# A change to a kernel

A Trainium2 kernel in Tile for eight cores. Each change is traced through the code before it is run; then its result is given, and at the end why.

## The inputs

From the reference program:

~~~python
kernel_name = 'mk_macaron_d1_jaxref_r8_d86179'
~~~

The reference program's inputs, by name, type and shape, before any split over the cores:

~~~text
L0_attn_x: bfloat16 [2, 1024, 128]
L0_attn_W_kv_down: bfloat16 [128, 128]
L0_attn_W_k_up: bfloat16 [128, 128]
L0_attn_W_v_up: bfloat16 [128, 128]
L0_attn_W_q: bfloat16 [128, 128]
L0_attn_W_q_rope: bfloat16 [128, 32]
L0_attn_W_k_rope: bfloat16 [128, 32]
L0_attn_W_o: bfloat16 [128, 128]
L0_ffn_gate_weight: bfloat16 [32, 128]
L0_ffn_gate_up_proj: bfloat16 [32, 192, 128]
L0_ffn_down_proj: bfloat16 [32, 128, 96]
~~~

## The kernel

This version passes the check below. Parts that the changes do not touch are left out, as marked.

~~~python
import numpy as np
import ml_dtypes
import concourse.bass as bass
from concourse import mybir
BF = mybir.dt.bfloat16
F = mybir.dt.float32
I32 = mybir.dt.int32
H = mybir.dt.float16
ACT = mybir.ActivationFunctionType
OP = mybir.AluOpType
AX = mybir.AxisListType
GROUPS = [list(range(8))]
P = 128
SCALE = 1.0 / float(np.sqrt(40.0))
BIG = -30000.0
SAFE = 60.0
EPS = 1e-5
def input_shard_spec():
    c = ("core_a", "core_b", "hbm")
    return {"L0_ffn_gate_up_proj": (c, None, None), "L0_ffn_down_proj": (c, None, None)}
def _tables():
    inv = 1.0 / 10000.0 ** (np.arange(0, 32, 2, dtype=np.float32) / 32)
# ... lines 23 to 26 left out
    il = np.arange(16)
# ... lines 28 to 55 left out
def ln(nc, wk, x, xn, epst, mhalf):
    st = wk.tile([P, 6], F, name="ln_st")
    mv = wk.tile([P, 2], F, name="ln_mv")
    rs = wk.tile([P, 1], F, name="ln_rs")
    nc.vector.bn_stats(out=st[:], in_=x)
    nc.vector.bn_aggr(out=mv[:], in_=st[:])
    nc.gpsimd.tensor_scalar(out=rs[:], in0=mv[:, 1:2], scalar1=EPS, scalar2=None, op0=OP.add)
    nc.gpsimd.tensor_tensor(out=rs[:], in0=rs[:], in1=mhalf, op=OP.pow)
    nc.vector.tensor_scalar(out=xn, in0=x, scalar1=mv[:, 0:1], scalar2=rs[:], op0=OP.subtract, op1=OP.mult)
def load(tc, s, ins, cp):
    nc = tc.nc
    pcf_h, pcb_h, cb_h = [nc.inline_tensor(a, name=n) for a, n in zip(_tables(), ("t_pcf", "t_pcb", "t_cb"))]
    s.xb = cp.tile([P, 2, P], BF, name="xb")
    s.cb = cp.tile([P, 276], BF, name="cb")
    s.pcf = cp.tile([P, 264], F, name="pcf")
    s.pcb = cp.tile([P, P], BF, name="pcb")
    s.gw = cp.tile([32, P], BF, name="gw")
    s.wg = cp.tile([P, 2, 3, P], BF, name="wg")
    s.dn = cp.tile([P, 4, 96], BF, name="dn")
    s.wd = cp.tile([P, P], BF, name="wd")
    s.up = cp.tile([P, 288], BF, name="up")
    s.wq = cp.tile([P, P], BF, name="wq")
    s.wqr = cp.tile([P, 32], BF, name="wqr")
    s.wop = cp.tile([P, 4, P], BF, name="wop")
    gu = ins["L0_ffn_gate_up_proj"]
    for g, eng in enumerate((nc.scalar, nc.sync)):
        eng.dma_start(out=s.wg[:, g, :, :], in_=gu[:, g * 96:(g + 1) * 96, :].rearrange("e (kj s) d -> e kj s d", s=3))
    pid = nc.sync.partition_id()
    nc.sync.dma_start(out=s.xb[:], in_=ins["L0_attn_x"].rearrange("b (i c) d -> i b c d", c=8)[:, :, bass.ds(pid, 1), :])
    s.warm = cp.tile([P, 1], F, name="warm")
    s.cf = cp.tile([P, P], F, name="cf")
    nc.vector.memset(s.warm[:], 0.0)
    nc.scalar.activation(out=s.warm[:], in_=s.warm[:], func=ACT.Silu)
# ... lines 89 to 99 left out
    s.mhalf = cp.tile([P, 1], F, name="mhalf")
# ... lines 101 to 103 left out
    s.idt = cp.tile([P, P], BF, name="idt")
    nc.vector.tensor_copy(out=s.idt[:], in_=s.cf[:])
    s.one = cp.tile([P, P], BF, name="one")
    nc.vector.memset(s.one[:], 1.0)
    nc.vector.memset(s.wop[:].rearrange("p a b -> p (a b)").bitcast(F), 0.0)
    s.idb = s.idt[:]
    s.onesb = s.one[:]
    s.ub = s.cb[:, 0:128]
# ... lines 112 to 114 left out
def load_late(tc, ins, s):
    wo = ins["L0_attn_W_o"].rearrange("(g h r) d -> h r g d", h=4, r=8)
    for h in range(4):
        tc.nc.sync.dma_start(out=s.wop[h * 32:h * 32 + 8, :, :], in_=wo[h])
def bcast(tc, dst, src, pat, view=None, stream=None):
    with tc.collective(replica_groups=GROUPS, shared_outs=[dst], sems=1, stream=stream) as cc:
        (recv,) = cc.sems
        n = cc.remote_dma_broadcast_einops(dst if view is None else view, src, remote_sem=recv, repeat=pat)
        cc.wait_inc(recv, n, acquire=[dst])
def route_local(nc, s, wk, ps, xnt32, mask, em, rec):
    pl = ps.tile([P, 32], F, tag="misc", name="pl")
    nc.tensor.matmul(pl[:], lhsT=xnt32, rhs=s.gt[:], start=True, stop=True)
    lg = wk.tile([P, 32], F, name="lg")
    m8 = wk.tile([P, 8], F, name="m8")
    rep = wk.tile([P, 32], F, name="rep")
    sm = wk.tile([P, 1], F, name="sm")
# ... lines 131 to 134 left out
    nm = wk.tile([P, 1], F, name="nm")
    th = wk.tile([P, 32], F, name="th")
    td = wk.tile([P, 32], F, name="td")
# ... lines 138 to 145 left out
def route_global(nc, s, wk, ps, mall, b, em, wexp):
    pp = ps.tile([P, 32], F, tag="misc", name="pp")
    seq = [(s.lm[:, r, :], mall(r, b)) for r in range(8)]
    if b:
        seq += [(s.onesb, mall(r, 0)) for r in range(8)]
    for k, (a, m) in enumerate(seq):
        nc.tensor.matmul(pp[:], lhsT=a, rhs=m, start=(k == 0), stop=(k == len(seq) - 1))
    wkx = wk.tile([P, 32, 4], H, name="wkx")
    nc.vector.scalar_tensor_tensor(out=wkx[:], in0=pp[:, :, None].to_broadcast([P, 32, 4]), scalar=127.5, in1=em[:, :, None].to_broadcast([P, 32, 4]), op0=OP.is_lt, op1=OP.mult)
    pe = ps.tile([P, P], F, tag="misc", name="pe")
    nc.tensor.matmul(pe[:], lhsT=wkx[:].rearrange("p e k -> p (e k)"), rhs=s.idb, start=True, stop=True)
    nc.scalar.copy(out=wexp, in_=pe[:])
def chunk_w(s, gu, j):
    return s.wt[:].rearrange("p r f -> p (r f)")[:, bass.ds(gu * 24 + j, P, step=48)]
def general(tc, s, outs):
    nc = tc.nc
    with tc.sbuf_pool(name="g_c", bufs=1) as gp, tc.sbuf_pool(name="g_w", bufs=2) as wk, tc.psum_pool(name="g_ps", bufs=2) as ps:
        xt = gp.tile([P, 2, P], F, name="g_x")
        nc.vector.tensor_copy(out=xt[:], in_=s.xb[:])
        def lnt(b, xnt, xnt32=None):
            xn = wk.tile([P, P], F, name="g_xn")
            ln(nc, wk, xt[:, b, :], xn[:], None, s.mhalf[:])
            pt = ps.tile([P, P], F, tag="misc", name="g_pt")
            nc.tensor.transpose(pt[:], xn[:], s.cf[:])
            nc.scalar.copy(out=xnt, in_=pt[:])
            if xnt32 is not None:
                nc.vector.tensor_copy(out=xnt32, in_=pt[:])
        def moe():
            mask = gp.tile([P, 2, 32], BF, name="g_mask")
            mall = gp.tile([P, 8, 2, 32], BF, name="g_mall")
            em = gp.tile([P, 2, 32], F, name="g_em")
            rec = gp.tile([P, 2], F, name="g_rec")
            xnt = gp.tile([P, 2, P], H, name="g_xnt")
            for b in range(2):
                x32 = wk.tile([P, P], F, name="g_x32")
# ... lines 181 to 183 left out
            for b in range(2):
                wexp = wk.tile([P, P], H, name="g_wexp")
                route_global(nc, s, wk, ps, lambda r, bb: mall[:, r, bb, :], b, em[:, b, :], wexp[:])
                hw = wk.tile([P, 24, P], BF, name="g_hw")
                for j in range(24):
                    pgu = ps.tile([P, 2, P], F, tag="misc", name="g_pgu")
                    for gu in range(2):
                        nc.tensor.matmul(pgu[:, gu, :], lhsT=chunk_w(s, gu, j), rhs=xnt[:, b, :], start=True, stop=True)
                    sg = wk.tile([P, P], BF, name="g_sg")
                    h = wk.tile([P, P], BF, name="g_h")
# ... lines 194 to 196 left out
                po = ps.tile([P, P], F, tag="misc", name="g_po")
# ... lines 198 to 200 left out
        def attn():
            iv = gp.tile([P, 8, P], F, name="g_iv")
            cv = gp.tile([P, 1], F, name="g_cv")
# ... lines 204 to 206 left out
            kl = gp.tile([P, 2, 2, P], H, name="g_kl")
            ql = gp.tile([P, 2, 2, P], H, name="g_ql")
            vl = gp.tile([P, 2, P], H, name="g_vl")
            ka = gp.tile([P, 8, 2, 2, P], H, name="g_ka")
            va = gp.tile([P, 8, 2, P], H, name="g_va")
            for b in range(2):
                xnt = wk.tile([P, P], H, name="g_xa")
                lnt(b, xnt[:])
                for base, dst in ((0, kl), (3, ql)):
                    pk = ps.tile([P, 3, P], F, tag="misc", name="g_pk")
                    for a in range(3):
                        nc.tensor.matmul(pk[:, a, :], lhsT=s.wkq[:, base + a, :], rhs=xnt[:], start=(a == 0), stop=(a == 2), skip_group_check=True)
                    ms = wk.tile([P, P], F, name="g_ms")
                    nk = wk.tile([P, 2, P], F, name="g_nk")
# ... lines 221 to 223 left out
                pv = ps.tile([P, P], F, tag="misc", name="g_pv")
# ... lines 225 to 228 left out
            for b in range(2):
                at = wk.tile([P, 16, 32], BF, name="g_at")
                nc.vector.memset(at[:], 0.0)
                for h in range(16):
                    g, h4 = h // 4, h % 4
                    a, r0 = g // 2, (g % 2) * 64
                    qh = wk.tile([P, P], H, name="g_qh")
                    nc.vector.tensor_mul(qh[r0:r0 + 64], ql[r0:r0 + 64, b, a, :], s.mq[r0:r0 + 64, h4:h4 + 1].to_broadcast([64, P]))
                    sc = wk.tile([P, 8, P], F, name="g_sc")
                    for c4 in range(2):
                        pq = ps.tile([P, 4, P], F, tag="misc", name="g_pq")
                        nc.tensor.matmul(pq[:], lhsT=qh[r0:r0 + 64], rhs=ka[r0:r0 + 64, c4 * 4:c4 * 4 + 4, b, a, :], start=True, stop=True)
                        nc.vector.tensor_add(sc[:, c4 * 4:c4 * 4 + 4, :], pq[:], iv[:, c4 * 4:c4 * 4 + 4, :])
                    mx = wk.tile([P, 1], F, name="g_mx")
                    nc.vector.tensor_reduce(out=mx[:], in_=sc[:], axis=AX.XY, op=OP.max)
                    nc.vector.tensor_scalar(out=mx[:], in0=mx[:], scalar1=-1.0, scalar2=None, op0=OP.mult)
                    w = wk.tile([P, 8, P], BF, name="g_w")
                    sm = wk.tile([P, 1], F, name="g_sm")
                    nc.scalar.activation(out=w[:], in_=sc[:], func=ACT.Exp, scale=1.0, bias=mx[:], accum_out=sm[:])
                    pw = ps.tile([P, 8, P], BF, tag="misc", name="g_pw")
                    for c in range(8):
                        nc.tensor.transpose(pw[:, c, :], w[:, c, :], s.idb)
                    wt = wk.tile([P, 8, P], BF, name="g_wt")
                    nc.vector.tensor_copy(out=wt[:], in_=pw[:])
                    po = ps.tile([P, 8], F, tag="misc", name="g_pav")
# ... lines 254 to 257 left out
                pa = ps.tile([P, 4, P], BF, tag="misc", name="g_pa")
                for g in range(4):
                    nc.tensor.transpose(pa[:, g, :], at[:, 4 * g:4 * g + 4, :].rearrange("p a b -> p (a b)"), s.idb)
                att = wk.tile([P, 4, P], BF, name="g_att")
                nc.vector.tensor_copy(out=att[:], in_=pa[:])
                po2 = ps.tile([P, P], F, tag="misc", name="g_po2")
# ... lines 264 to 269 left out
        for b in range(2):
            fb = wk.tile([P, P], BF, name="g_fb")
            fa = gp.tile([P, 8, P], BF, name=f"g_fa{b}")
            nc.vector.tensor_copy(out=fb[:], in_=xt[:, b, :])
            bcast(tc, fa[:], fb[:], "R p d -> S p R d")
            nc.sync.dma_start(out=outs[0][b].rearrange("(i c) d -> i c d", c=8), in_=fa[:])
def route_local(nc, s, wk, ps, xnt32, mask, em, rec):
    softmax, fin = route_mask(nc, s, wk, ps, xnt32, mask)
    softmax()
    fin(em, rec)
def route_mask(nc, s, wk, ps, xnt32, mask):
    pl = ps.tile([P, 32], F, tag="misc", name="pl")
    nc.tensor.matmul(pl[:], lhsT=xnt32, rhs=s.gt[:], start=True, stop=True)
    m8 = wk.tile([P, 8], F, name="m8")
    lg = wk.tile([P, 32], F, name="lg")
    rep = wk.tile([P, 32], F, name="rep")
    nc.vector.max(out=m8[:], in_=pl[:])
    nc.vector.tensor_copy(out=lg[:], in_=pl[:])
    nc.vector.match_replace(out=rep[:], in_to_replace=m8[:], in_values=lg[:], imm_value=-3.0e38)
    nc.vector.tensor_tensor(out=mask, in0=rep[:], in1=lg[:], op=OP.not_equal)
    nm = wk.tile([P, 1], F, name="nm")
    th = wk.tile([P, 32], F, name="th")
    nc.vector.tensor_scalar(out=nm[:], in0=m8[:, 0:1], scalar1=-0.5, scalar2=None, op0=OP.mult)
    def softmax():
        nc.scalar.activation(out=th[:], in_=lg[:], func=ACT.Tanh, scale=0.5, bias=nm[:])
    def fin(em, rec):
        td = wk.tile([P, 32], F, name="td")
        sm = wk.tile([P, 1], F, name="sm")
        nc.vector.tensor_scalar(out=td[:], in0=th[:], scalar1=-1.0, scalar2=1.0, op0=OP.mult, op1=OP.add)
        nc.vector.reciprocal(out=td[:], in_=td[:])
        nc.vector.scalar_tensor_tensor(out=td[:], in0=th[:], scalar=1.0, in1=td[:], op0=OP.add, op1=OP.mult)
        nc.vector.scalar_tensor_tensor(out=em, in0=td[:], scalar=1.0, in1=mask, op0=OP.mult, op1=OP.mult, accum_out=sm[:])
        nc.vector.reciprocal(out=rec, in_=sm[:])
    return softmax, fin
def route_select(nc, s, wk, mall, b):
    ms = wk.tile([P, 8, 32], BF, name="msel")
    nc.vector.tensor_mul(ms[:], mall(slice(0, 8), b), s.ltx[:])
    return ms
def route_count(nc, s, wk, ps, mall, b, em, ms):
    pp = ps.tile([P, 32], F, tag="misc", name="pp")
    seq = [(s.ub, mall(r, b)) for r in range(8)]
    if b:
        seq += [(s.onesb, mall(r, 0)) for r in range(8)]
    seq += [(s.idb, ms[:, r, :]) for r in range(8)]
    for k, (a, m) in enumerate(seq):
        nc.tensor.matmul(pp[:], lhsT=a, rhs=m, start=(k == 0), stop=(k == len(seq) - 1))
    wkx = wk.tile([P, 32, 4], H, name="wkx")
    nc.vector.scalar_tensor_tensor(out=wkx[:], in0=pp[:, :, None].to_broadcast([P, 32, 4]), scalar=127.5, in1=em[:, :, None].to_broadcast([P, 32, 4]), op0=OP.is_lt, op1=OP.mult)
    return wkx
def route_expand(nc, s, ps, wkx, wexp):
    pe = ps.tile([P, P], F, tag="misc", name="pe")
    nc.tensor.matmul(pe[:], lhsT=wkx[:].rearrange("p e k -> p (e k)"), rhs=s.idb, start=True, stop=True)
    nc.scalar.copy(out=wexp, in_=pe[:])
def route_global(nc, s, wk, ps, mall, b, em, wexp):
    wkx = route_count(nc, s, wk, ps, mall, b, em, route_select(nc, s, wk, mall, b))
    route_expand(nc, s, ps, wkx, wexp)
def chunk_w(s, gu, j):
    return s.wt[j // 8][:].rearrange("p r f -> p (r f)")[:, bass.ds(gu * 8 + j % 8, P, step=16)]
def chunk_d(s, j):
    return s.dt[:, (j % 8) * 3 + j // 8, :]
def rope_k(nc, wk, cs, n, m, out):
    ms = wk.tile([P, P], H, name="ms")
    nk = wk.tile([P, 2, P], H, name="nk")
    nc.vector.tensor_mul(ms[:], m, cs[:, 1, :])
    nc.vector.tensor_mul(nk[:], n, cs[:, 0:1, :].to_broadcast([P, 2, P]))
    for a in range(2):
        nc.vector.tensor_add(out(a), nk[:, a, :].rearrange("p (kb il) -> p kb il", il=16), ms[:].rearrange("p (kb il) -> p kb il", il=16))
def rope_q(nc, wk, cs, n, m, out):
    mq = wk.tile([P, P], H, name="mq")
    nq = wk.tile([P, 2, P], H, name="nq")
    nc.vector.tensor_mul(mq[:], m, cs[:, 1, :])
    nc.vector.tensor_mul(nq[:], n, cs[:, 0:1, :].to_broadcast([P, 2, P]))
    nc.vector.tensor_add(out, nq[:], mq[:, None, :].to_broadcast([P, 2, P]))
class Attention:
    def __init__(self, nc, tc, s, cp, wk, ps, cc, b, sems):
        self.nc, self.tc, self.s, self.wk, self.ps, self.cc, self.b = nc, tc, s, wk, ps, cc, b
        self.kl = cp.tile([P, 2, P], H, name=f"kl{b}")
        self.vl = cp.tile([P, P], H, name=f"vl{b}")
        self.ql = cp.tile([P, 2, P], H, name=f"ql{b}")
        self.qblk = cp.tile([P, 2, 4, P], H, name=f"qblk{b}")
        self.kall = [cp.tile([P, 8, P], H, name=f"kall{b}{a}") for a in range(2)]
        self.vall = cp.tile([P, 8, P], H, name=f"vall{b}")
        self.vaug = cp.tile([P, 8, 16, 32], H, name=f"vaug{b}")
        self.st = cp.tile([P, 4], F, name=f"st{b}")
        self.ns = 3 if b else 1
        self.sall = cp.tile([P, 8, self.ns], F, name=f"sall{b}")
        self.smx = cp.tile([P, self.ns], F, name=f"smx{b}")
        self.sct = cp.tile([P, 1], F, name=f"sct{b}")
        self.sems = sems
        self.tiles = []
# ... lines 360 to 363 left out
        self.av = None
        self.live = {}
    def dsts(self):
        return [t[:] for t in (*self.kall, self.vall, self.sall)]
    def kview(self, a):
        return self.kl[:, a, :].rearrange("p (il kb) -> p kb il", kb=8)
    def send_k(self, a):
        gather(self.cc, self.sems[a], self.kall[a][:], self.kl[:, a, :], "R p f -> S p R f")
    def send_v(self):
        gather(self.cc, self.sems[2], self.vall[:], self.vl[:].rearrange_multi_partition("(kb il) d -> kb il d", il=16), "R kb il d -> S R il kb d",
               view=self.vall[:].rearrange_multi_partition("(r il) kb d -> r il kb d", il=16))
    def norms(self, k, eng):
        nc = self.nc
        src = (self.kl, self.ql)[k]
        sq = self.wk.tile([P, 2, P], BF, name="sq")
        eng.tensor_mul(sq[:], src[:], src[:])
        pn = self.ps.tile([P, 2, P], F, tag="misc", name="pn")
        nc.tensor.matmul(pn[:], lhsT=self.s.onesb, rhs=sq[:], start=True, stop=True)
        return pn
    def largest(self, k, pn):
        k = self.ns if k else 0
        self.nc.vector.tensor_reduce(out=self.st[:, k:k + 1], in_=pn[:], axis=AX.XY, op=OP.max)
    def send_stats(self):
        gather(self.cc, self.sems[3], self.sall[:], self.st[:, 0:self.ns], "R p f -> S p R f")
    def spread_q(self):
        for a in range(2):
            self.nc.vector.tensor_mul(self.qblk[:, a].rearrange("p h (x t) -> p h x t", t=32), self.ql[:, a, :].rearrange("p (x t) -> p x t", t=32)[:, None].to_broadcast([P, 4, 4, 32]),
                                      self.s.mqx.rearrange("p (h t) -> p h t", t=32)[:, :, None, :].to_broadcast([P, 4, 4, 32]))
    def bound(self):
        nc = self.nc
        nc.vector.tensor_reduce(out=self.smx[:], in_=self.sall[:].rearrange("p r f -> p f r"), axis=AX.X, op=OP.max)
        nc.vector.tensor_scalar(out=self.sct[:], in0=self.smx[:, 0:1], scalar1=self.st[:, self.ns:self.ns + 1], scalar2=SAFE * SAFE, op0=OP.mult, op1=OP.is_le)
    def fill_v(self):
        for half in range(2):
            self.nc.gpsimd.tensor_copy(out=self.vaug[:, 4 * half:4 * half + 4, :, 0:8], in_=self.vall[:, 4 * half:4 * half + 4, :].rearrange("p k (h r) -> p k h r", r=8))
    def scores(self, n):
        nc, s = self.nc, self.s
        sc = self.ps.tile([P, 2, 512], F, tag="sc", name="sc", bufs=2)
        wt = self.wk.tile([P, 2, 512], BF, name="wt", bufs=3)
        lay, off = [], 0
        for kb, a in self.tiles[n]:
            nq = P - 16 * kb
            lay.append((kb, a, off, nq))
            off += 4 * nq
        for k, (kb, a, off, nq) in enumerate(lay):
            for gp in range(2):
                r = slice(64 * gp, 64 * gp + 64)
                o = sc[:, gp, off:off + 4 * nq].rearrange("p (h q) -> p h q", h=4)
                nc.tensor.matmul(o, lhsT=self.kall[a][:].rearrange("p r f -> p (r f)")[r, bass.ds(kb, P, step=8)], rhs=self.qblk[r, a, :, 16 * kb:P], start=(k == 0), stop=False, skip_group_check=True, tile_position=(64 * gp, 0))
        for k, (kb, a, off, nq) in enumerate(lay):
            for gp in range(2):
                r = slice(64 * gp, 64 * gp + 64)
                o = sc[:, gp, off:off + 4 * nq].rearrange("p (h q) -> p h q", h=4)
                nc.tensor.matmul(o[:, :, 0:16], lhsT=s.pcb[r, :], rhs=s.mrhs[r, None, :].to_broadcast([64, 4, 16]), start=False, stop=(k == len(lay) - 1), skip_group_check=True, tile_position=(64 * gp, 0))
        nc.scalar.activation(out=wt[:], in_=sc[:], func=ACT.Exp, scale=self.sct[:])
        self.live[n] = (wt, lay)
    def values(self, n):
        nc = self.nc
        wt, lay = self.live.pop(n)
        if self.av is None:
            self.av = self.ps.tile([P, 4, P], F, tag="av", name=f"av{self.b}", bufs=2)
        for k, (kb, a, off, nq) in enumerate(lay):
            for gp in range(2):
                g = 2 * a + gp
                for h in range(4):
                    nc.tensor.matmul(self.av[32 * h:32 * h + 32, g, 16 * kb:P], lhsT=self.vaug[:, kb, 4 * g + h, :], rhs=wt[:, gp, off + h * nq:off + (h + 1) * nq],
                                     start=(n == 0 and k == 0 and gp == 0), stop=(n == len(self.tiles) - 1 and k == len(lay) - 1 and gp == 1), skip_group_check=True, tile_position=(0, 32 * h))
    def finish(self, xin, xout):
        for _ in self.finish_steps(xin, xout):
            pass
    def finish_steps(self, xin, xout):
        nc, s, wk = self.nc, self.s, self.wk
        t1 = wk.tile([P, 16, 32], F, name="t1")
        nc.vector.transpose(out=t1[:].rearrange("p a b -> p (a b)"), in_=self.av[:].rearrange("p a b -> p (a b)"))
        yield
        rc = wk.tile([P, 16], F, name="rc")
        nc.vector.reciprocal(out=rc[:], in_=t1[:, :, 8])
        nc.vector.tensor_mul(s.apad[:, :, 0:8], t1[:, :, 0:8], rc[:, :, None].to_broadcast([P, 16, 8]))
        yield
        at = wk.tile([P, 512], H, name="at")
        nc.vector.transpose(out=at[:], in_=s.apad[:].rearrange("p a b -> p (a b)"))
        yield
        po = self.ps.tile([P, P], F, tag="misc", name="pwo")
        for g in range(4):
            nc.tensor.matmul(po[:], lhsT=at[:, g * P:(g + 1) * P], rhs=s.wop[:, g, :], start=(g == 0), stop=(g == 3))
        nc.vector.tensor_add(xout, po[:], xin)
        yield
class Moe:
    def __init__(self, nc, s, cp, wk, ps, tag):
        self.nc, self.s, self.wk, self.ps = nc, s, wk, ps
        self.h = cp.tile([P, 24, P], H, name="h" + tag)
        self.hw = cp.tile([P, 24, P], H, name="hw" + tag)
        self.wexp = cp.tile([P, P], H, name="wexp" + tag)
        self.em = cp.tile([P, 32], F, name="em" + tag)
        self.rec = cp.tile([P, 1], F, name="rec" + tag)
        self.pend = {}
    def hidden(self, q, xnt, act=False):
        nc = self.nc
        pg = self.ps.tile([P, 2, 4, P], F, tag="sc", name="sc_gu", bufs=2)
        for gu in range(2):
            for j in range(4):
                nc.tensor.matmul(pg[:, gu, j, :], lhsT=chunk_w(self.s, gu, 4 * q + j), rhs=xnt, start=(j == 0), stop=(j == 3), skip_group_check=True)
        if act:
            sg = self.wk.tile([P, 4, P], H, name="sgh")
            uu = self.wk.tile([P, 4, P], H, name="uuh")
            nc.scalar.activation(out=sg[:], in_=pg[:, 0], func=ACT.Silu)
            nc.scalar.copy(out=uu[:], in_=pg[:, 1])
            self.pend[q] = (uu[:], sg[:])
        else:
            sg = self.wk.tile([P, 4, P], F, name="sg")
            nc.scalar.activation(out=sg[:], in_=pg[:, 0], func=ACT.Silu)
            self.pend[q] = (pg[:, 1], sg[:])
    def mul(self, q):
        u, sg = self.pend.pop(q)
        self.nc.vector.tensor_mul(self.h[:, 4 * q:4 * q + 4, :], u, sg)
    def weigh(self, q, pool=False):
        (self.nc.gpsimd if pool else self.nc.vector).tensor_mul(self.hw[:, 4 * q:4 * q + 4, :], self.h[:, 4 * q:4 * q + 4, :], self.wexp[:, None, :].to_broadcast([P, 4, P]))
    def down(self, q):
        if q == 0:
            self.po = self.ps.tile([P, P], F, tag="misc", name="po")
        for j in range(4 * q, 4 * q + 4):
            self.nc.tensor.matmul(self.po[:], lhsT=self.hw[:, j, :], rhs=chunk_d(self.s, j), start=(j == 0), stop=(j == 23))
    def add(self, xin, xout):
        self.nc.vector.scalar_tensor_tensor(out=xout, in0=self.po[:], scalar=self.rec[:], in1=xin, op0=OP.mult, op1=OP.add)
def gather(cc, sem, dst, src, pat, view=None):
    n = cc.remote_dma_broadcast_einops(dst if view is None else view, src, remote_sem=sem, repeat=pat)
    cc.wait_inc(sem, n, acquire=[dst])
def fast(tc, s, ins, outs, cp, wk, ps):
    nc = tc.nc
    s.apad = cp.tile([P, 16, 32], H, name="apad")
    x1 = cp.tile([P, P], F, name="x1")
    x2 = cp.tile([P, P], F, name="x2")
    fb = [cp.tile([P, P], BF, name=f"fb{b}") for b in range(2)]
    fa = [cp.tile([P, 8, P], BF, name=f"fa{b}") for b in range(2)]
    s.wt = [cp.tile([P, 8, 256], BF, name=f"wt{k}") for k in range(3)]
    wtl = cp.tile([P, 3, 16, 2, 8], BF, name="wtl")
    s.dt = cp.tile([P, 24, P], BF, name="dt")
    dtp = cp.tile([P, 3, P], BF, name="dtp")
    s.gt = cp.tile([P, 32], F, name="gt")
    s.ltx = cp.tile([P, 8, 32], BF, name="ltx")
    s.wkq = cp.tile([P, 6, P], H, name="wkq")
    s.wv = cp.tile([P, P], H, name="wv")
    mask = [cp.tile([P, 32 + k], BF, name=f"mask{k}") for k in range(2)]
    mall = [cp.tile([P, 8, 32 + k], BF, name=f"mall{k}") for k in range(2)]
    m1, m3 = (Moe(nc, s, cp, wk, ps, k) for k in "13")
    at = {}
    ones = float(np.array([0x3C003C00], np.uint32).view(np.float32)[0])
    def stats(x, tag):
        st = wk.tile([P, 6], F, name="ln_st")
        mv = cp.tile([P, 2], F, name="mv_" + tag)
        nc.vector.bn_stats(out=st[:], in_=x)
        nc.vector.bn_aggr(out=mv[:], in_=st[:])
        return mv
    def rstd(mv, tag):
        rs = cp.tile([P, 1], F, name="rs_" + tag)
        nc.gpsimd.tensor_scalar(out=rs[:], in0=mv[:, 1:2], scalar1=EPS, scalar2=None, op0=OP.add)
        nc.gpsimd.tensor_tensor(out=rs[:], in0=rs[:], in1=s.mhalf[:], op=OP.pow)
        return rs
    def norm(x, mv, rs):
        xn = wk.tile([P, P], F, name="xn")
        nc.vector.tensor_scalar(out=xn[:], in0=x, scalar1=mv[:, 0:1], scalar2=rs[:], op0=OP.subtract, op1=OP.mult)
        return xn
    def flip(xn):
        pt = ps.tile([P, P], F, tag="misc", name="ptx")
        nc.tensor.transpose(pt[:], xn[:], s.cf[:])
        return pt
    def f16(pt, tag, copy):
        xnt = cp.tile([P, P], H, name="xnt_" + tag)
        copy(out=xnt[:], in_=pt[:])
        return xnt
    def f32(pt, tag):
        x32 = cp.tile([P, P], F, name="x32_" + tag)
        nc.vector.tensor_copy(out=x32[:], in_=pt[:])
        return x32
    def emit(b, sem):
        gather(cc, sem, fa[b][:], fb[b][:], "R p d -> S p R d")
        nc.sync.dma_start(out=outs[0][b].rearrange("(i c) d -> i c d", c=8), in_=fa[b][:])
    a1 = Attention(nc, tc, s, cp, wk, ps, None, 1, None)
    a0 = Attention(nc, tc, s, cp, wk, ps, None, 0, None)
    shared = [t[:] for t in (*s.wt, s.dt, *mall, *fa)] + a1.dsts() + a0.dsts()
    dtl = nc.dram_tensor("down_t", [P, 3, P], BF)
    with tc.collective(replica_groups=GROUPS, shared_outs=shared, sems=16) as cc, tc.manual_schedule():
        S = list(cc.sems)
        a1.cc = a0.cc = cc
        a1.sems, a0.sems = S[8:12], S[12:16]
# ... lines 549 to 553 left out
        def wflip(k, copy):
            pw = ps.tile([P, 2, 16, 8], BF, tag="misc", name="pw")
            for g in range(2):
                nc.tensor.transpose(pw[:, g, :, :].rearrange("p a b -> p (a b)"), s.wg[:, g, k, :], s.idb)
            copy(out=wtl[:, k].rearrange("p e g j -> p g e j"), in_=pw[:])
            gather(cc, S[k], s.wt[k][:], wtl[:, k].rearrange("p e g j -> p (e g j)"), "R p f -> S p R f")
        dw = ps.tile([P, 4, P], F, tag="av", name="dw", bufs=2)
        def keep_warm(n):
            for k in range(n):
                nc.tensor.matmul(dw[:, 0, :], lhsT=s.idb, rhs=s.idb, start=True, stop=True)
        keep_warm(11)
        wflip(0, nc.vector.tensor_copy)
        mva = stats(s.xb[:, 0, :], "a")
        rsa = rstd(mva, "a")
        keep_warm(2)
# ... lines 569 to 571 left out
        pg = ps.tile([P, 32], BF, tag="misc", name="pg")
        nc.tensor.transpose(pg[:], s.gw[:], s.idb[0:32, 0:32])
        nc.scalar.copy(out=s.gt[:], in_=pg[:])
        keep_warm(8)
        mvc = stats(s.xb[:, 1, :], "c")
        rsc = rstd(mvc, "c")
        dnv = s.dn[:].rearrange("p e f -> p (e f)")
        pd = ps.tile([P, 3, P], BF, tag="misc", name="pd")
        for k in range(3):
            nc.tensor.transpose(pd[:, k, :], dnv[:, bass.ds(k, P, step=3)], s.idb)
        nc.scalar.mul(out=dtp[:], in_=pd[:], mul=0.5)
        keep_warm(8)
        xa = norm(s.xb[:, 0, :], mva, rsa)
        pt = flip(xa)
        xnta = f16(pt, "a", nc.scalar.copy)
        x32a = f32(flip(xa), "a")
        wdt = cp.tile([P, P], BF, name="wdt")
        pw = ps.tile([P, P], BF, tag="misc", name="pwd")
        nc.tensor.transpose(pw[:], s.wd[:], s.idb)
        nc.scalar.copy(out=wdt[:], in_=pw[:])
        keep_warm(6)
        xc = norm(s.xb[:, 1, :], mvc, rsc)
        nc.sync.dma_start(out=dtl[:, :, :], in_=dtp[:])
        load_late(tc, ins, s)
        nc.gpsimd.tensor_copy(out=s.ltx[:], in_=s.pcf[:, 256:264, None].to_broadcast([P, 8, 32]))
        cs = s.pcf[:, 0:256].rearrange("p (k t) -> p k t", k=2)
        cs16 = cp.tile([P, 2, P], H, name="cs16")
# ... lines 599 to 601 left out
        gather(cc, S[4], mall[0][:], mask[0][:], "R p e -> S p R e")
        m1.hidden(0, xnta[:])
        nc.gpsimd.tensor_scalar(out=kv[:, 3:5, :, 0:32], in0=s.wq[:].rearrange("p (a c r) -> p a c r", a=2, c=2), scalar1=SCALE, scalar2=None, op0=OP.mult)
        for a in range(2):
# ... lines 606 to 609 left out
        m1.mul(0)
        m1.hidden(1, xnta[:])
        fin1(m1.em[:], m1.rec[:])
        pc = flip(xc)
        xntc = f16(pc, "c", nc.scalar.copy)
        pf = ps.tile([P, 288], F, tag="misc", name="pf")
        nc.tensor.matmul(pf[:], lhsT=wdt[:], rhs=s.up[:], start=True, stop=True)
        m1.mul(1)
        nc.scalar.copy(out=kv[:, 0:2, :, 0:32], in_=pf[:, 0:128].rearrange("p (a c r) -> p a c r", a=2, c=2))
        nc.scalar.copy(out=kv[:, 0:2, :, 32:64], in_=pf[:, None, None, 256:288].to_broadcast([P, 2, 2, 32]))
        nc.scalar.mul(out=kv[:, 2, :, 32:48], in_=pf[:, None, 272:288].to_broadcast([P, 2, 16]), mul=-1.0)
        nc.scalar.copy(out=kv[:, 2, :, 48:64], in_=pf[:, None, 256:272].to_broadcast([P, 2, 16]))
        nc.scalar.copy(out=s.wv[:], in_=pf[:, 128:256])
        def keys(xnt):
            pk = ps.tile([P, 3, P], F, tag="misc", name="pk")
            for a in range(3):
                nc.tensor.matmul(pk[:, a, :], lhsT=s.wkq[:, a, :], rhs=xnt, start=(a == 0), stop=(a == 2), skip_group_check=True)
            pv = ps.tile([P, P], F, tag="av", name="pv", bufs=2)
            nc.tensor.matmul(pv[:], lhsT=xnt, rhs=s.wv[:], start=True, stop=True)
            return pk, pv
        def queries(xnt):
            pq = ps.tile([P, 3, P], F, tag="misc", name="pq")
            for a in range(3):
                nc.tensor.matmul(pq[:, a, :], lhsT=s.wkq[:, 3 + a, :], rhs=xnt, start=(a == 0), stop=(a == 2), skip_group_check=True)
            return pq
        m1.hidden(2, xnta[:], act=True)
        pk, pv = keys(xntc[:])
        pk16 = cp.tile([P, 3, P], H, name="pk16")
        nc.scalar.copy(out=pk16[:], in_=pk[:])
        m1.mul(2)
        sel = route_select(nc, s, wk, lambda r, _: mall[0][:, r, :], 0)
        m1.hidden(3, xnta[:])
        nc.scalar.copy(out=a1.vl[:], in_=pv[:])
        wkx = route_count(nc, s, wk, ps, lambda r, _: mall[0][:, r, :], 0, m1.em[:], sel)
        rope_k(nc, wk, cs16, pk16[:, 0:2, :], pk16[:, 2, :], a1.kview)
        gather(cc, S[3], s.dt[:], dtl[:, :, :].rearrange("(q j) k d -> q (j k) d", j=8), "R q a d -> S R q a d", view=s.dt[:].rearrange_multi_partition("(r q) a d -> r q a d", q=16))
        a1.send_k(0)
        a1.send_k(1)
        a1.send_v()
        m1.mul(3)
        m1.hidden(4, xnta[:], act=True)
        route_expand(nc, s, ps, wkx, m1.wexp[:])
        pq = queries(xntc[:])
        pq16 = cp.tile([P, 3, P], H, name="pq16")
        m1.weigh(0)
        m1.weigh(1, pool=True)
        m1.mul(4)
        m1.hidden(5, xnta[:])
        nc.scalar.copy(out=pq16[:], in_=pq[:])
        nc.scalar.activation(out=s.warm[:], in_=s.warm[:], func=ACT.Exp)
        m1.weigh(2)
        m1.weigh(3, pool=True)
        m1.weigh(4)
        m1.mul(5)
        m1.weigh(5)
        for q in range(6):
            m1.down(q)
        nc.vector.tensor_reduce(out=a1.st[:, 1:3], in_=wtl[:].rearrange("p s e g j -> p g (s e) j"), axis=AX.XY, op=OP.max, apply_absolute_value=True)
        pn = a1.norms(0, nc.gpsimd)
        a1.largest(0, pn)
        a1.send_stats()
        rope_q(nc, wk, cs16, pq16[:, 0:2, :], pq16[:, 2, :], a1.ql[:])
        pn = a1.norms(1, nc.gpsimd)
        m1.add(s.xb[:, 0, :], x1[:])
        mvd = stats(x1[:], "d")
        rsd = rstd(mvd, "d")
        a1.fill_v()
        nc.gpsimd.memset(a0.vaug[:].rearrange("p a b c -> p (a b c)").bitcast(F), ones)
        a1.spread_q()
        xd = norm(x1[:], mvd, rsd)
        a1.largest(1, pn)
        a1.bound()
        a1.scores(0)
        a1.scores(1)
        pt = flip(xd)
        xntd = f16(pt, "d", nc.vector.tensor_copy)
        a1.values(0)
        pk, pv = keys(xntd[:])
        pq = queries(xntd[:])
        a1.scores(2)
        rope_k(nc, wk, cs, pk[:, 0:2, :], pk[:, 2, :], a0.kview)
        a0.send_k(0)
        a0.send_k(1)
        pn = a0.norms(0, nc.vector)
        rope_q(nc, wk, cs, pq[:, 0:2, :], pq[:, 2, :], a0.ql[:])
        a0.largest(0, pn)
        a0.send_stats()
        nc.vector.tensor_copy(out=a0.vl[:], in_=pv[:])
        a0.send_v()
        a1.values(1)
        a1.scores(3)
        pn = a0.norms(1, nc.gpsimd)
        a0.spread_q()
        a0.largest(1, pn)
        a0.bound()
        a0.fill_v()
        a1.values(2)
        a1.scores(4)
        a1.values(3)
        a1.scores(5)
        a1.values(4)
        a1.scores(6)
        a1.values(5)
        a0.scores(0)
        a1.values(6)
        a0.scores(1)
        mn = cp.tile([P, 4], F, name="mn")
        fine0 = cp.tile([P, 1], F, name="fine0")
        fine = cp.tile([P, 1], I32, name="fine")
        wsq = cp.tile([P, 2], F, name="wsq")
        ones32 = cp.tile([P, P], F, name="ones32")
        def filled(k):
            pc = ps.tile([P, 32], F, tag="misc", name="pc")
            for r in range(8):
                nc.tensor.matmul(pc[:], lhsT=s.onesb, rhs=mall[k][:, r, 0:32], start=(r == 0), stop=(r == 7))
            nc.vector.tensor_reduce(out=mn[:, k:k + 1], in_=pc[:], axis=AX.X, op=OP.min)
        nc.gpsimd.memset(ones32[:], 1.0)
        for n in range(9):
# ... lines 728 to 730 left out
            else:
                a1.scores(n)
# ... lines 733 to 735 left out
            if n == 5:
                pw2 = ps.tile([P, 2], F, tag="misc", name="pw2")
# ... lines 738 to 740 left out
                nc.vector.scalar_tensor_tensor(out=fine0[:], in0=mn[:, 0:1], scalar=127.5, in1=mn[:, 3:4], op0=OP.is_ge, op1=OP.mult)
                nc.vector.tensor_mul(mask[1][:, 32:33], a0.sct[:], a1.sct[:])
        nc.scalar.activation(out=s.warm[:], in_=s.warm[:], func=ACT.Silu)
        a0.finish(x1[:], x2[:])
        a1.values(7)
        a1.values(8)
        mve = stats(x2[:], "e")
        rse = rstd(mve, "e")
        fins = a1.finish_steps(s.xb[:, 1, :], fb[1][:])
        next(fins)
        xe = norm(x2[:], mve, rse)
        pt = flip(xe)
        xnte = f16(pt, "e", nc.scalar.copy)
        next(fins)
        x32e = f32(flip(xe), "e")
        next(fins)
        mall3 = lambda r, _: mall[1][:, r, 0:32]
        smax3, fin3 = route_mask(nc, s, wk, ps, x32e[:], mask[1][:, 0:32])
        gather(cc, S[5], mall[1][:], mask[1][:], "R p e -> S p R e")
        m3.hidden(0, xnte[:])
        smax3()
        m3.mul(0)
        m3.hidden(1, xnte[:], act=True)
        fin3(m3.em[:], m3.rec[:])
        m3.hidden(2, xnte[:])
        sel = route_select(nc, s, wk, mall3, 0)
        m3.mul(1)
        wkx = route_count(nc, s, wk, ps, mall3, 0, m3.em[:], sel)
        next(fins)
        emit(1, S[7])
        m3.mul(2)
        m3.hidden(3, xnte[:], act=True)
        route_expand(nc, s, ps, wkx, m3.wexp[:])
        m3.weigh(1, pool=True)
        m3.weigh(0)
        m3.mul(3)
        m3.hidden(4, xnte[:], act=True)
        m3.weigh(2)
        m3.down(0)
        m3.weigh(3)
        m3.hidden(5, xnte[:])
        m3.down(1)
        m3.down(2)
        m3.mul(4)
        m3.weigh(4)
        m3.down(3)
        filled(1)
        nc.vector.tensor_reduce(out=mn[:, 2:3], in_=mall[1][:, :, 32:33], axis=AX.XY, op=OP.min)
        m3.mul(5)
        m3.weigh(5)
        m3.down(4)
        m3.down(5)
        nc.vector.tensor_mul(mn[:, 2:3], mn[:, 2:3], fine0[:])
        nc.vector.tensor_scalar(out=fine[:], in0=mn[:, 1:2], scalar1=127.5, scalar2=mn[:, 2:3], op0=OP.is_ge, op1=OP.mult)
        m3.add(x2[:], fb[0][:])
        emit(0, S[6])
    return fine
def kernel(tc, ins, outs):
    nc = tc.nc
    with tc.sbuf_pool(name="cp", bufs=1) as cp:
        with tc.sbuf_pool(name="wk", bufs=2) as wk, tc.psum_pool(name="ps", bufs=2) as ps:
            s = S()
            fine = fast(tc, s, ins, outs, cp, wk, ps)
        flag = nc.values_load(fine[0:1, 0:1], min_val=0, max_val=1)
        with tc.If(flag < 1):
            general(tc, s, outs)
~~~

## The check

Each version is built for the chip and then run in the instruction-level simulator with its race detector on. The run must end, and the outputs must be finite and agree with the reference within bounds. A version can fail by a data race, a semaphore race, a deadlock, NaN or inf, wrong values, a read of memory that it has not written, or a refusal by the build. The simulator fills memory that was never written with NaN and refuses most reads of bytes that still belong to an earlier tile. Tile gives a tile its slot at its first write; tiles of one tag take their slots in the order in which the code first writes them, while other ready work may be reordered; a deadlock over slots is found when the kernel is built.

## Change 1, to the kernel above

~~~diff
--- before.py
+++ after.py
@@ -78,13 +78,15 @@
     s.wqr = cp.tile([P, 32], BF, name="wqr")
     s.wop = cp.tile([P, 4, P], BF, name="wop")
     gu = ins["L0_ffn_gate_up_proj"]
-    for g, eng in enumerate((nc.scalar, nc.sync)):
-        eng.dma_start(out=s.wg[:, g, :, :], in_=gu[:, g * 96:(g + 1) * 96, :].rearrange("e (kj s) d -> e kj s d", s=3))
+    for g in range(2):
+        nc.scalar.dma_start(out=s.wg[:, g, :, :], in_=gu[:, g * 96:(g + 1) * 96, :].rearrange("e (kj s) d -> e kj s d", s=3))
     pid = nc.sync.partition_id()
     nc.sync.dma_start(out=s.xb[:], in_=ins["L0_attn_x"].rearrange("b (i c) d -> i b c d", c=8)[:, :, bass.ds(pid, 1), :])
     s.warm = cp.tile([P, 1], F, name="warm")
     s.cf = cp.tile([P, P], F, name="cf")
     nc.vector.memset(s.warm[:], 0.0)
+    s.one = cp.tile([P, P], BF, name="one")
+    nc.vector.memset(s.one[:], 1.0)
     nc.scalar.activation(out=s.warm[:], in_=s.warm[:], func=ACT.Silu)
     nc.scalar.dma_start(out=s.gw[:], in_=ins["L0_ffn_gate_weight"][:, :])
     nc.scalar.dma_start(out=s.dn[:], in_=ins["L0_ffn_down_proj"].rearrange("e d f -> d e f"))
@@ -103,8 +105,6 @@
     nc.gpsimd.affine_select(out=s.cf[:], in_=s.cf[:], pattern=[[-1, P]], base=0, channel_multiplier=1, compare_op=OP.is_equal, fill=0.0)
     s.idt = cp.tile([P, P], BF, name="idt")
     nc.vector.tensor_copy(out=s.idt[:], in_=s.cf[:])
-    s.one = cp.tile([P, P], BF, name="one")
-    nc.vector.memset(s.one[:], 1.0)
     nc.vector.memset(s.wop[:].rearrange("p a b -> p (a b)").bitcast(F), 0.0)
     s.idb = s.idt[:]
     s.onesb = s.one[:]
@@ -327,13 +327,14 @@
     return s.wt[j // 8][:].rearrange("p r f -> p (r f)")[:, bass.ds(gu * 8 + j % 8, P, step=16)]
 def chunk_d(s, j):
     return s.dt[:, (j % 8) * 3 + j // 8, :]
-def rope_k(nc, wk, cs, n, m, out):
+def rope_k(nc, wk, cs, n, m, out, eng=None):
     ms = wk.tile([P, P], H, name="ms")
     nk = wk.tile([P, 2, P], H, name="nk")
-    nc.vector.tensor_mul(ms[:], m, cs[:, 1, :])
-    nc.vector.tensor_mul(nk[:], n, cs[:, 0:1, :].to_broadcast([P, 2, P]))
+    eng = eng or nc.vector
+    eng.tensor_mul(ms[:], m, cs[:, 1, :])
+    eng.tensor_mul(nk[:], n, cs[:, 0:1, :].to_broadcast([P, 2, P]))
     for a in range(2):
-        nc.vector.tensor_add(out(a), nk[:, a, :].rearrange("p (kb il) -> p kb il", il=16), ms[:].rearrange("p (kb il) -> p kb il", il=16))
+        eng.tensor_add(out(a), nk[:, a, :].rearrange("p (kb il) -> p kb il", il=16), ms[:].rearrange("p (kb il) -> p kb il", il=16))
 def rope_q(nc, wk, cs, n, m, out):
     mq = wk.tile([P, P], H, name="mq")
     nq = wk.tile([P, 2, P], H, name="nq")
@@ -457,6 +458,7 @@
         self.em = cp.tile([P, 32], F, name="em" + tag)
         self.rec = cp.tile([P, 1], F, name="rec" + tag)
         self.pend = {}
+        self.done = 0
     def hidden(self, q, xnt, act=False):
         nc = self.nc
         pg = self.ps.tile([P, 2, 4, P], F, tag="sc", name="sc_gu", bufs=2)
@@ -479,10 +481,11 @@
     def weigh(self, q, pool=False):
         (self.nc.gpsimd if pool else self.nc.vector).tensor_mul(self.hw[:, 4 * q:4 * q + 4, :], self.h[:, 4 * q:4 * q + 4, :], self.wexp[:, None, :].to_broadcast([P, 4, P]))
     def down(self, q):
-        if q == 0:
+        if self.done == 0:
             self.po = self.ps.tile([P, P], F, tag="misc", name="po")
         for j in range(4 * q, 4 * q + 4):
-            self.nc.tensor.matmul(self.po[:], lhsT=self.hw[:, j, :], rhs=chunk_d(self.s, j), start=(j == 0), stop=(j == 23))
+            self.nc.tensor.matmul(self.po[:], lhsT=self.hw[:, j, :], rhs=chunk_d(self.s, j), start=(self.done == 0), stop=(self.done == 23))
+            self.done += 1
     def add(self, xin, xout):
         self.nc.vector.scalar_tensor_tensor(out=xout, in0=self.po[:], scalar=self.rec[:], in1=xin, op0=OP.mult, op1=OP.add)
 def gather(cc, sem, dst, src, pat, view=None):
@@ -557,11 +560,11 @@
                 nc.tensor.transpose(pw[:, g, :, :].rearrange("p a b -> p (a b)"), s.wg[:, g, k, :], s.idb)
             copy(out=wtl[:, k].rearrange("p e g j -> p g e j"), in_=pw[:])
             gather(cc, S[k], s.wt[k][:], wtl[:, k].rearrange("p e g j -> p (e g j)"), "R p f -> S p R f")
-        dw = ps.tile([P, 4, P], F, tag="av", name="dw", bufs=2)
-        def keep_warm(n):
+        def keep_warm(n, tag="av"):
+            dw = ps.tile([P, 4, P], F, tag=tag, name="dw", bufs=2)
             for k in range(n):
-                nc.tensor.matmul(dw[:, 0, :], lhsT=s.idb, rhs=s.idb, start=True, stop=True)
-        keep_warm(11)
+                nc.tensor.matmul(dw[:, 0, :], lhsT=s.onesb, rhs=s.onesb, start=True, stop=True)
+        keep_warm(24)
         wflip(0, nc.vector.tensor_copy)
         mva = stats(s.xb[:, 0, :], "a")
         rsa = rstd(mva, "a")
@@ -575,21 +578,16 @@
         keep_warm(8)
         mvc = stats(s.xb[:, 1, :], "c")
         rsc = rstd(mvc, "c")
+        xa = norm(s.xb[:, 0, :], mva, rsa)
+        pt = flip(xa)
+        xnta = f16(pt, "a", nc.scalar.copy)
+        x32a = f32(flip(xa), "a")
         dnv = s.dn[:].rearrange("p e f -> p (e f)")
         pd = ps.tile([P, 3, P], BF, tag="misc", name="pd")
         for k in range(3):
             nc.tensor.transpose(pd[:, k, :], dnv[:, bass.ds(k, P, step=3)], s.idb)
         nc.scalar.mul(out=dtp[:], in_=pd[:], mul=0.5)
-        keep_warm(8)
-        xa = norm(s.xb[:, 0, :], mva, rsa)
-        pt = flip(xa)
-        xnta = f16(pt, "a", nc.scalar.copy)
-        x32a = f32(flip(xa), "a")
-        wdt = cp.tile([P, P], BF, name="wdt")
-        pw = ps.tile([P, P], BF, tag="misc", name="pwd")
-        nc.tensor.transpose(pw[:], s.wd[:], s.idb)
-        nc.scalar.copy(out=wdt[:], in_=pw[:])
-        keep_warm(6)
+        keep_warm(4)
         xc = norm(s.xb[:, 1, :], mvc, rsc)
         nc.sync.dma_start(out=dtl[:, :, :], in_=dtp[:])
         load_late(tc, ins, s)
@@ -601,12 +599,16 @@
         smax1, fin1 = route_mask(nc, s, wk, ps, x32a[:], mask[0][:])
         gather(cc, S[4], mall[0][:], mask[0][:], "R p e -> S p R e")
         m1.hidden(0, xnta[:])
+        wdt = cp.tile([P, P], BF, name="wdt")
+        pw = ps.tile([P, P], BF, tag="misc", name="pwd")
+        nc.tensor.transpose(pw[:], s.wd[:], s.idb)
         nc.gpsimd.tensor_scalar(out=kv[:, 3:5, :, 0:32], in0=s.wq[:].rearrange("p (a c r) -> p a c r", a=2, c=2), scalar1=SCALE, scalar2=None, op0=OP.mult)
         for a in range(2):
             nc.gpsimd.tensor_scalar(out=kv[:, 3 + a, :, 32:64], in0=s.wqr[:, None, :].to_broadcast([P, 2, 32]), scalar1=SCALE, scalar2=None, op0=OP.mult)
         nc.gpsimd.tensor_scalar(out=kv[:, 5, :, 32:48], in0=s.wqr[:, None, 16:32].to_broadcast([P, 2, 16]), scalar1=-SCALE, scalar2=None, op0=OP.mult)
         nc.gpsimd.tensor_scalar(out=kv[:, 5, :, 48:64], in0=s.wqr[:, None, 0:16].to_broadcast([P, 2, 16]), scalar1=SCALE, scalar2=None, op0=OP.mult)
         smax1()
+        nc.scalar.copy(out=wdt[:], in_=pw[:])
         m1.mul(0)
         m1.hidden(1, xnta[:])
         fin1(m1.em[:], m1.rec[:])
@@ -632,64 +634,65 @@
             for a in range(3):
                 nc.tensor.matmul(pq[:, a, :], lhsT=s.wkq[:, 3 + a, :], rhs=xnt, start=(a == 0), stop=(a == 2), skip_group_check=True)
             return pq
+        mall1 = lambda r, _: mall[0][:, r, :]
         m1.hidden(2, xnta[:], act=True)
         pk, pv = keys(xntc[:])
         pk16 = cp.tile([P, 3, P], H, name="pk16")
         nc.scalar.copy(out=pk16[:], in_=pk[:])
+        sel = route_select(nc, s, wk, mall1, 0)
         m1.mul(2)
-        sel = route_select(nc, s, wk, lambda r, _: mall[0][:, r, :], 0)
         m1.hidden(3, xnta[:])
         nc.scalar.copy(out=a1.vl[:], in_=pv[:])
-        wkx = route_count(nc, s, wk, ps, lambda r, _: mall[0][:, r, :], 0, m1.em[:], sel)
-        rope_k(nc, wk, cs16, pk16[:, 0:2, :], pk16[:, 2, :], a1.kview)
+        wkx = route_count(nc, s, wk, ps, mall1, 0, m1.em[:], sel)
+        rope_k(nc, wk, cs16, pk16[:, 0:2, :], pk16[:, 2, :], a1.kview, nc.gpsimd)
         gather(cc, S[3], s.dt[:], dtl[:, :, :].rearrange("(q j) k d -> q (j k) d", j=8), "R q a d -> S R q a d", view=s.dt[:].rearrange_multi_partition("(r q) a d -> r q a d", q=16))
+        m1.mul(3)
+        route_expand(nc, s, ps, wkx, m1.wexp[:])
+        m1.hidden(4, xnta[:], act=True)
         a1.send_k(0)
         a1.send_k(1)
         a1.send_v()
-        m1.mul(3)
-        m1.hidden(4, xnta[:], act=True)
-        route_expand(nc, s, ps, wkx, m1.wexp[:])
         pq = queries(xntc[:])
         pq16 = cp.tile([P, 3, P], H, name="pq16")
+        m1.weigh(1, pool=True)
         m1.weigh(0)
-        m1.weigh(1, pool=True)
         m1.mul(4)
         m1.hidden(5, xnta[:])
         nc.scalar.copy(out=pq16[:], in_=pq[:])
         nc.scalar.activation(out=s.warm[:], in_=s.warm[:], func=ACT.Exp)
         m1.weigh(2)
         m1.weigh(3, pool=True)
+        m1.mul(5)
         m1.weigh(4)
-        m1.mul(5)
         m1.weigh(5)
-        for q in range(6):
+        for q in (0, 2, 1, 4, 3, 5):
             m1.down(q)
-        nc.vector.tensor_reduce(out=a1.st[:, 1:3], in_=wtl[:].rearrange("p s e g j -> p g (s e) j"), axis=AX.XY, op=OP.max, apply_absolute_value=True)
-        pn = a1.norms(0, nc.gpsimd)
-        a1.largest(0, pn)
-        a1.send_stats()
         rope_q(nc, wk, cs16, pq16[:, 0:2, :], pq16[:, 2, :], a1.ql[:])
-        pn = a1.norms(1, nc.gpsimd)
         m1.add(s.xb[:, 0, :], x1[:])
         mvd = stats(x1[:], "d")
         rsd = rstd(mvd, "d")
+        pn = a1.norms(0, nc.vector)
+        pnq = a1.norms(1, nc.vector)
+        xd = norm(x1[:], mvd, rsd)
+        nc.vector.tensor_reduce(out=a1.st[:, 1:3], in_=wtl[:].rearrange("p s e g j -> p g (s e) j"), axis=AX.XY, op=OP.max, apply_absolute_value=True)
         a1.fill_v()
         nc.gpsimd.memset(a0.vaug[:].rearrange("p a b c -> p (a b c)").bitcast(F), ones)
+        a1.largest(0, pn)
+        a1.send_stats()
+        pt = flip(xd)
+        a1.largest(1, pnq)
+        xntd = f16(pt, "d", nc.vector.tensor_copy)
         a1.spread_q()
-        xd = norm(x1[:], mvd, rsd)
-        a1.largest(1, pn)
         a1.bound()
         a1.scores(0)
         a1.scores(1)
-        pt = flip(xd)
-        xntd = f16(pt, "d", nc.vector.tensor_copy)
-        a1.values(0)
         pk, pv = keys(xntd[:])
         pq = queries(xntd[:])
-        a1.scores(2)
         rope_k(nc, wk, cs, pk[:, 0:2, :], pk[:, 2, :], a0.kview)
         a0.send_k(0)
         a0.send_k(1)
+        a1.values(0)
+        a1.scores(2)
         pn = a0.norms(0, nc.vector)
         rope_q(nc, wk, cs, pq[:, 0:2, :], pq[:, 2, :], a0.ql[:])
         a0.largest(0, pn)
@@ -698,7 +701,7 @@
         a0.send_v()
         a1.values(1)
         a1.scores(3)
-        pn = a0.norms(1, nc.gpsimd)
+        pn = a0.norms(1, nc.vector)
         a0.spread_q()
         a0.largest(1, pn)
         a0.bound()
@@ -706,12 +709,8 @@
         a1.values(2)
         a1.scores(4)
         a1.values(3)
-        a1.scores(5)
+        a0.scores(0)
         a1.values(4)
-        a1.scores(6)
-        a1.values(5)
-        a0.scores(0)
-        a1.values(6)
         a0.scores(1)
         mn = cp.tile([P, 4], F, name="mn")
         fine0 = cp.tile([P, 1], F, name="fine0")
@@ -729,7 +728,7 @@
             if n < 7:
                 a0.scores(n + 2)
             else:
-                a1.scores(n)
+                a1.scores(n - 2)
             if n == 3:
                 filled(0)
                 nc.vector.tensor_mul(wsq[:], a1.smx[:, 1:3], a1.smx[:, 1:3])
@@ -740,60 +739,64 @@
                 nc.vector.tensor_scalar(out=mn[:, 3:4], in0=wsq[:, 0:1], scalar1=wsq[:, 1:2], scalar2=(60000.0 / 128.0) ** 2, op0=OP.mult, op1=OP.is_le)
                 nc.vector.scalar_tensor_tensor(out=fine0[:], in0=mn[:, 0:1], scalar=127.5, in1=mn[:, 3:4], op0=OP.is_ge, op1=OP.mult)
                 nc.vector.tensor_mul(mask[1][:, 32:33], a0.sct[:], a1.sct[:])
+        a1.values(5)
+        a1.scores(7)
+        a1.values(6)
+        a1.scores(8)
         nc.scalar.activation(out=s.warm[:], in_=s.warm[:], func=ACT.Silu)
         a0.finish(x1[:], x2[:])
         a1.values(7)
         a1.values(8)
+        keep_warm(16, "misc")
         mve = stats(x2[:], "e")
         rse = rstd(mve, "e")
-        fins = a1.finish_steps(s.xb[:, 1, :], fb[1][:])
-        next(fins)
         xe = norm(x2[:], mve, rse)
         pt = flip(xe)
         xnte = f16(pt, "e", nc.scalar.copy)
-        next(fins)
         x32e = f32(flip(xe), "e")
-        next(fins)
+        fins = a1.finish_steps(s.xb[:, 1, :], fb[1][:])
         mall3 = lambda r, _: mall[1][:, r, 0:32]
+        m3.hidden(0, xnte[:])
         smax3, fin3 = route_mask(nc, s, wk, ps, x32e[:], mask[1][:, 0:32])
         gather(cc, S[5], mall[1][:], mask[1][:], "R p e -> S p R e")
-        m3.hidden(0, xnte[:])
+        m3.mul(0)
         smax3()
-        m3.mul(0)
         m3.hidden(1, xnte[:], act=True)
-        fin3(m3.em[:], m3.rec[:])
         m3.hidden(2, xnte[:])
         sel = route_select(nc, s, wk, mall3, 0)
+        fin3(m3.em[:], m3.rec[:])
         m3.mul(1)
         wkx = route_count(nc, s, wk, ps, mall3, 0, m3.em[:], sel)
-        next(fins)
-        emit(1, S[7])
+        route_expand(nc, s, ps, wkx, m3.wexp[:])
         m3.mul(2)
         m3.hidden(3, xnte[:], act=True)
-        route_expand(nc, s, ps, wkx, m3.wexp[:])
         m3.weigh(1, pool=True)
         m3.weigh(0)
+        m3.hidden(4, xnte[:], act=True)
         m3.mul(3)
-        m3.hidden(4, xnte[:], act=True)
         m3.weigh(2)
         m3.down(0)
         m3.weigh(3)
         m3.hidden(5, xnte[:])
+        m3.down(2)
         m3.down(1)
-        m3.down(2)
         m3.mul(4)
         m3.weigh(4)
         m3.down(3)
-        filled(1)
-        nc.vector.tensor_reduce(out=mn[:, 2:3], in_=mall[1][:, :, 32:33], axis=AX.XY, op=OP.min)
         m3.mul(5)
         m3.weigh(5)
         m3.down(4)
         m3.down(5)
+        filled(1)
+        nc.vector.tensor_reduce(out=mn[:, 2:3], in_=mall[1][:, :, 32:33], axis=AX.XY, op=OP.min)
+        next(fins)
+        m3.add(x2[:], fb[0][:])
+        emit(0, S[6])
         nc.vector.tensor_mul(mn[:, 2:3], mn[:, 2:3], fine0[:])
         nc.vector.tensor_scalar(out=fine[:], in0=mn[:, 1:2], scalar1=127.5, scalar2=mn[:, 2:3], op0=OP.is_ge, op1=OP.mult)
-        m3.add(x2[:], fb[0][:])
-        emit(0, S[6])
+        for _ in fins:
+            pass
+        emit(1, S[7])
     return fine
 def kernel(tc, ins, outs):
     nc = tc.nc
~~~

### Trace

1. Hunks in order.
 - `load`: both `s.wg` loads go on the scalar queue. `s.one` and its memset move up.
 - `rope_k`: gains `eng`.
 - `Moe`: `done` counter drives `start`/`stop` in `down`.
 - `keep_warm`: a fresh `dw` per call, tag selectable, operands `s.onesb`, 24 trips first.
 - Prologue: the `xa` norm and flips move before `pd`. `wdt` moves after `m1.hidden(0)`, its copy after `smax1()`.
 - First MoE: `rope_k` on GpSimd, sends and `route_expand` reordered, down order 0,2,1,4,3,5.
 - Middle: a1 norms on the vector engine, both held at once; `keys`/`queries` before `a1.values(0)`.
 - Loop: a1 scores 5 and 6 at n=7 and 8; 7 and 8 after it.
 - Tail: `keep_warm(16, "misc")`, second MoE reordered, `fins` and `emit(1)` at the end.

2. New early readers. `keep_warm` reads `s.onesb`. `nc.vector.memset(s.one[:], 1.0)` fills all of `s.one`, and `s.onesb = s.one[:]` stays in `load`. The unseen lines 549 to 553 are not needed for this, since the passing `keep_warm` already read `s.idb`, bound beside it. The `s.wg` halves are disjoint destinations and keep their DMA dependencies.

3. PSUM space. `sc` is [P,2,512] fp32, 4 KiB, two banks, times two: 4 banks. `av` is one bank times two, `misc` one bank times two. `dw` is 4*128*4 = 2048 bytes, exactly one bank, so putting it in `misc` leaves the total at 8.

4. Does a `dw` tile per call block `av`? Each `dw` is written only by PE matmuls and never read, so its slot frees on completion of earlier PE work. The next `av` tiles are `pv` for c, `pv` for d, `a1.av`, `a0.av`. The first `pv` is emptied by the copy to `a1.vl`, the second by `nc.vector.tensor_copy(out=a0.vl[:], in_=pv[:])`, which is coded before any a0 `values`. So `a1.av` and `a0.av` end up holding the two slots, and the late `keep_warm` avoids them through `"misc"`. No cycle.

5. `misc` in the prologue. `pt`, second `ptx`, `pd`, `pl`, `pwd`, `ptx` for c, `pf`, `pk`: each has its reader issued before the tile two later is written. The tight one is `pwd`, whose copy waits behind `smax1()` on ScalarE. `smax1` needs `lg` and `nm` from the vector engine, which depend only on `pl`. `pf` needs `pwd` freed, and anyway reads `wdt` from that copy. Clean.

6. `misc` around the first down. `pp` is freed by the `wkx` instruction, `pe` by `route_expand`'s copy, `pq` by the `pq16` copy. Then `po` is opened. Next, `a1.norms(0)` and `a1.norms(1)` want slots while `po` is live? `m1.add` is coded before both, so `po` is read first. Now `pn` and `pnq` hold both slots and `flip(xd)` wants a third: `a1.largest(0, pn)` precedes the flip on the vector engine and depends on nothing from the flip. `pk` and `pq` for d then need `pnq` and `ptx` freed: `largest(1, pnq)` and the `xntd` copy both come first. The a0 `pn` follows `rope_k`, the last reader of `pk`. Closed.

7. Statistics bytes. `send_stats` sends `st[:, 0:3]`: column 0 from `largest(0)`, columns 1 and 2 from the moved `tensor_reduce`, both earlier. `largest(1, pnq)` writes column 3, outside the bytes being sent. `bound()` comes after it and reads column 3. Both `norms` follow their `rope` writers, `a1.kl` and `a1.ql`.

8. GpSimd legality. The GpSimd `rope_k` is given `pk16` and `cs16`, both SBUF; `ms`, `nk` and `a1.kl` are SBUF too. The Trainium skill's PSUM page forbids GpSimd any PSUM operand, and none appears. The a0 call, with `pk` in PSUM, passes no `eng` and stays on `nc.vector`. Each operation uses the same partitions, and Tile supplies waits between the engines. `send_k` reads `kl` after the adds.

9. Accumulation flags. m1: q=0 gives `done` 0 to 3, start on the first matmul only; the middle q=1 runs at 8 to 11; q=5 reaches 23 and stops. Each j picks matching `hw[:, j, :]` and `chunk_d(s, j)`, so only summation order changes. m3 uses 0,2,1,3,4,5 on its own counter. Every `weigh(q)` is coded before its `down(q)`: m3 `weigh(1, pool=True)` and `weigh(2)` precede `down(2)` and `down(1)`.

10. `sc` and gate buffers. m1: `hidden(3)` needs `mul(1)`, earlier; `hidden(4)` needs the ScalarE reads of 2; `hidden(5)` needs `mul(3)`, earlier. m3: `hidden(2)` needs `mul(0)`; `hidden(4)` needs `mul(2)`, coded before `hidden(3)`; `hidden(5)` needs only ScalarE reads of 3. `sgh` with two buffers: 1, 3, 4; tile 4 reuses 1's, read by `mul(1)`. `mul(3)` after `hidden(4)` is therefore harmless.

11. Scores. a1 scored 0 to 4 before the loop and valued 0 to 4. The diff context shows `if n < 7:` with `a0.scores(n + 2)`: n=0 scores 2, n=6 scores 8, n=7 gives a1 5, n=8 gives a1 6. The line before the `if` is left out. After the loop: values 5, scores 7, values 6, scores 8, then values 7 and 8. Every index once, in order; a1 start at n=0, stop at 8. The three `wt` buffers cover at most about two live a1/a0 tiles at each step.

12. Tail. `m3.hidden(0)` reads `xnte`, already written. `route_mask` writes `mask[1][:, 0:32]`; column 32 came at n==5, both before the gather. `fin3` precedes `route_count`, which reads `m3.em`. `po` and `filled(1)`'s `pc` use two `misc` slots; `pwo` comes when the rest of `fins` runs, after `m3.add` and the reduce. `s.apad` is rewritten only after a0's `at` transpose. `emit(0)` and `emit(1)` use separate `fa`, `fb` and semaphores S[6] and S[7]; every core runs the same order, so the swap cannot cross-block.

13. Weighing. No fault was found. The riskiest new access is `flip(xd)` with `pn` and `pnq` both live in two `misc` slots; `a1.largest(0, pn)` ahead of it closes that. The forecast is that the version passes.

Verdict before the run: it passes the check (chance of passing: 86 in 100).

### Result

The version passed the check.

## Why change 1 passed

A near version deadlocked:

~~~text
concourse.bass_interp.DeadlockException: Deadlock detected!
Tile av1_589 (needed by I-590, InstMatmult from kernel.py::430) is waiting for a slot of tag 'av' of pool 'ps' (bufs=2); all of that tag's slots are held by dw_208, pv_573.
If the tiles on a line above must be live at the same time, raise bufs= for their tag or give some of them another tag.
Core 0, ins I-591, InstMatmult from kernel.py::430 deadlocked waiting for instruction I-590, InstMatmult from kernel.py::430 to start in instruction I-591
Core 0, ins I-592, InstMatmult from kernel.py::430 deadlocked waiting for instruction I-591, InstMatmult from kernel.py::430 to start in instruction I-592
[cut]
~~~

From that version to this one:

~~~diff
--- before.py
+++ after.py
@@ -561,6 +561,6 @@
             copy(out=wtl[:, k].rearrange("p e g j -> p g e j"), in_=pw[:])
             gather(cc, S[k], s.wt[k][:], wtl[:, k].rearrange("p e g j -> p (e g j)"), "R p f -> S p R f")
-        dw = ps.tile([P, 4, P], F, tag="av", name="dw", bufs=2)
-        def keep_warm(n):
+        def keep_warm(n, tag="av"):
+            dw = ps.tile([P, 4, P], F, tag=tag, name="dw", bufs=2)
             for k in range(n):
                 nc.tensor.matmul(dw[:, 0, :], lhsT=s.onesb, rhs=s.onesb, start=True, stop=True)
@@ -748,5 +748,5 @@
         a1.values(7)
         a1.values(8)
-        keep_warm(16)
+        keep_warm(16, "misc")
         mve = stats(x2[:], "e")
         rse = rstd(mve, "e")
~~~

The easiest place to break was the two-slot `av` tag. `keys(xntd[:])` now runs before `a1.values(0)`, so `pv` is still live when `a1.av` gets its first write. One slot must therefore be free by then. The line that frees it is `dw = ps.tile([P, 4, P], F, tag=tag, name="dw", bufs=2)` inside `keep_warm`: each call's tile ends with that call.

The near version created `dw` once, outside, and used it last in `keep_warm(16)` after `a1.values(8)`. Its message shows `av1_589` waiting at I-590 while `dw_208` and `pv_573` hold both slots. `dw_208` could be released only after matmuls coded behind I-590. `pv_573` is likely the second `pv`. Its reader, the copy to `a0.vl`, is coded behind `a0.largest(0, pn)`, whose `norms` matmul also stands behind I-590 in the tensor engine's code order.

The rule comes from the message: a tile of a tag waits until one of its slots is free. In the starting kernel the single `dw` had no use after `keep_warm(6)`, and `a1.values(0)` preceded the second `keys`. Whether the per-call tile would suffice without `"misc"` is not run.

On a chip. No chip run of this version is shown, and a pass in the simulator leaves that open.

The trace in hindsight. The forecast was right. Step 4 decided it: each `dw` ends with its call, the late call uses `"misc"`, and the two accumulators get the `av` slots. Its account passes lightly over the tight moment, `a1.av` opening while the second `pv` is live; one `pv` plus one accumulator is two slots, so the conclusion stands. 

Step 13 named `flip(xd)` as the riskiest access; the near version's failure lay in `av`, which step 4 had closed. Step 11 rested on a left-out line for where `a0.values` falls in the loop, and step 2 set lines 549 to 553 aside. The pass settles these for the simulator only; the `misc` doubts of steps 5, 6 and 12, which are over slots, were settled when the kernel was built.

To carry over. When a warm-up PSUM tile gains a late use, or tiles of its tag are reordered, list which tiles hold the tag's slots at each first write, counting a tile created once as held until its last use.
